# A change to a kernel

A Trainium2 kernel in raw Bass. Each change is traced through the code before it is run; then its result is given, and at the end why.

## The kernel

This version passes the check below.

~~~python
from contextlib import ExitStack
import concourse.bass as bass
from concourse import mybir
from concourse.bass import IndirectOffsetOnAxis
P = 128
QUAD = 32
NQ = P // QUAD
def slots(features):
    return -(-features // NQ)
def dlrm_tower(nc, dense_t, ids, tables, w1p, w2, small, y):
    fp32 = mybir.dt.float32
    ALU = mybir.AluOpType
    ACT = mybir.ActivationFunctionType
    F = len(tables)
    D = tables[0].shape[1]
    B = ids.shape[0]
    TILES = B // P
    DENSE = dense_t.shape[0]
    JQ = slots(F)
    H1, H2 = w2.shape
    C1, C2 = H1 // P, H2 // P
    GF = 3
    GROUPS = F // GF
    FOURS = P // NQ
    CHUNK = 8
    CHUNKS = FOURS // CHUNK
    with ExitStack() as ctx:
        def sb(name, shape, dt=fp32):
            return ctx.enter_context(nc.sbuf_tensor(name, shape, dt))
        def pb(name, shape):
            return ctx.enter_context(nc.psum_tensor(name, shape, fp32))
        def sem(name):
            return ctx.enter_context(nc.semaphore(name))
        ids_sb = sb("ids_sb", [P, TILES, F], mybir.dt.int32)
        ident = sb("ident", [P, P])
        rows = sb("rows", [P, TILES, F, D])
        emb_t = sb("emb_t", [D, 2, FOURS, NQ, QUAD])
        pairs = sb("pairs", [P, 2, JQ, P])
        w1_sb = sb("w1_sb", [P, JQ, H1])
        w2_sb = sb("w2_sb", [P, C1, H2])
        small_sb = sb("small_sb", [P, C1 + 2 * C2])
        b1_sb, b2_sb, w3_sb = small_sb[:, :C1], small_sb[:, C1:C1 + C2], small_sb[:, C1 + C2:]
        h1 = sb("h1", [P, C1, P])
        h2 = sb("h2", [P, C2, P])
        y_sb = sb("y_sb", [1, B])
        rows_t_ps = [pb(f"rows_t_ps{k}", [P, 512]) for k in range(2)]
        gram_ps = [pb(f"gram_ps{k}", [P, CHUNK, P]) for k in range(2)]
        h1_ps = pb("h1_ps", [P, C1, P])
        h2_ps = pb("h2_ps", [P, 512])
        y_ps = h2_ps[0:1, C2 * P:(C2 + 1) * P]
        ids_in = sem("ids_in")
        dense_in = sem("dense_in")
        w1_in = sem("w1_in")
        w2_in = sem("w2_in")
        small_in = sem("small_in")
        ident_clear = sem("ident_clear")
        ident_ready = sem("ident_ready")
        gathered = [[sem(f"gathered_{t}_{g}") for g in range(GROUPS)] for t in range(TILES)]
        padded = sem("padded")
        rows_transposed = sem("rows_transposed")
        emb_t_ready = sem("emb_t_ready")
        gram_done = sem("gram_done")
        pairs_by_dve = sem("pairs_by_dve")
        pairs_by_act = sem("pairs_by_act")
        h1_done = sem("h1_done")
        h1_ready = sem("h1_ready")
        h2_done = sem("h2_done")
        h2_ready = sem("h2_ready")
        y_done = sem("y_done")
        y_ready = sem("y_ready")
        y_out = sem("y_out")
        DVE_MOVES = [(q, r) for q in (0, 1) for r in range(NQ)]
        ACT_MOVES = [(q, r) for q in (2, 3) for r in range(NQ)]
        def move_pairs(t, c, q, r):
            first = 1 if r == 0 else 0
            n = (F - 1 - r) // NQ + 1 - first
            j0 = r + NQ * first
            grams = gram_ps[(t * CHUNKS + c) % 2]
            src = grams[QUAD * q:QUAD * (q + 1), :, QUAD * q + j0:QUAD * q + j0 + NQ * (n - 1) + 1:NQ]
            s0 = QUAD * q + CHUNK * c
            dst = pairs[QUAD * r:QUAD * (r + 1), t % 2, first:first + n, s0:s0 + CHUNK]
            return dst, src.rearrange("p s j -> p j s")
        block = ctx.enter_context(nc.Block())
        @block.sync
        def _(sp):
            sp.dma_start(ids_sb[:], ids.rearrange("(t p) f -> p t f", p=P)).then_inc(ids_in, 16)
            sp.dma_start(small_sb[:], small).then_inc(small_in, 16)
            sp.dma_start(w1_sb[:], w1p.rearrange("s p n -> p s n")).then_inc(w1_in, 16)
            sp.dma_start(w2_sb[:], w2.rearrange("(c p) n -> p c n", p=P)).then_inc(w2_in, 16)
            sp.wait_ge(padded, 1)
            for t in range(TILES):
                if t >= 2:
                    sp.wait_ge(h1_done, t - 1)
                    sp.wait_ge(dense_in, 16 * t)
                sp.dma_start(pairs[0:DENSE, t % 2, 0, :], dense_t[:, t * P:(t + 1) * P]).then_inc(dense_in, 16)
            sp.wait_ge(y_ready, TILES)
            sp.dma_start(y, y_sb[:]).then_inc(y_out, 16)
            sp.wait_ge(y_out, 16)
        @block.gpsimd
        def _(pool):
            nc.gpsimd.memset(ident[:], 0.0).then_inc(ident_clear, 1)
            pool.wait_ge(ident_clear, 1)
            nc.gpsimd.affine_select(out=ident[:], in_=ident[:], compare_op=ALU.not_equal, fill=1.0, base=0,
                                    pattern=[[-1, P]], channel_multiplier=1).then_inc(ident_ready, 1)
            pool.wait_ge(ids_in, 16)
            for t in range(TILES):
                for f in range(F):
                    nc.gpsimd.indirect_dma_start(
                        rows[:, t, f, :], None, tables[f],
                        IndirectOffsetOnAxis(ap=ids_sb[:, t, f:f + 1], axis=0),
                    ).then_inc(gathered[t][f // GF], 16)
        @block.tensor
        def _(pe):
            for t in range(TILES):
                for g in range(GROUPS):
                    n = t * GROUPS + g
                    pe.wait_ge(gathered[t][g], 16 * GF)
                    if n == 0:
                        pe.wait_ge(ident_ready, 1)
                    if n >= 2:
                        pe.wait_ge(emb_t_ready, n - 1)
                    for k in range(GF):
                        last = nc.tensor.transpose(rows_t_ps[n % 2][:, k * P:(k + 1) * P],
                                                   rows[:, t, g * GF + k, :], ident[:])
                    last.then_inc(rows_transposed, 1)
                pe.wait_ge(emb_t_ready, GROUPS * (t + 1))
                if t == 0:
                    pe.wait_ge(padded, 1)
                for c in range(CHUNKS):
                    n = t * CHUNKS + c
                    if n >= 2:
                        pe.wait_ge(pairs_by_dve, n - 1)
                        pe.wait_ge(pairs_by_act, n - 1)
                    for s in range(CHUNK):
                        four = emb_t[:, t % 2, c * CHUNK + s, :, :]
                        last = nc.tensor.matmul(gram_ps[n % 2][:, s, :], four.rearrange("d q f -> d (q f)"),
                                                four.rearrange("d q f -> d (q f)"), start=True, stop=True)
                    last.then_inc(gram_done, 1)
                pe.wait_ge(pairs_by_dve, CHUNKS * (t + 1))
                pe.wait_ge(pairs_by_act, CHUNKS * (t + 1))
                pe.wait_ge(dense_in, 16 * (t + 1) if t >= 2 else 32)
                if t == 0:
                    pe.wait_ge(w1_in, 16)
                else:
                    pe.wait_ge(h1_ready, t)
                for c in range(C1):
                    for s in range(JQ):
                        last = nc.tensor.matmul(h1_ps[:, c, :], w1_sb[:, s, c * P:(c + 1) * P],
                                                pairs[:, t % 2, s, :], start=(s == 0), stop=(s == JQ - 1))
                last.then_inc(h1_done, 1)
                pe.wait_ge(h1_ready, t + 1)
                if t == 0:
                    pe.wait_ge(w2_in, 16)
                    pe.wait_ge(small_in, 16)
                else:
                    pe.wait_ge(y_ready, t)
                for c in range(C2):
                    for k in range(C1):
                        last = nc.tensor.matmul(h2_ps[:, c * P:(c + 1) * P], w2_sb[:, k, c * P:(c + 1) * P],
                                                h1[:, k, :], start=(k == 0), stop=(k == C1 - 1))
                last.then_inc(h2_done, 1)
                pe.wait_ge(h2_ready, t + 1)
                for k in range(C2):
                    last = nc.tensor.matmul(y_ps, w3_sb[:, k:k + 1], h2[:, k, :],
                                            start=(k == 0), stop=(k == C2 - 1))
                last.then_inc(y_done, 1)
        @block.vector
        def _(dve):
            nc.vector.memset(emb_t[:, :, :, :, F:QUAD], 0.0)
            nc.vector.memset(pairs[:, :, 0, :], 0.0)
            nc.vector.memset(pairs[:, :, JQ - 1, :], 0.0).then_inc(padded, 1)
            dve.wait_ge(padded, 1)
            for t in range(TILES):
                if t >= 2:
                    dve.wait_ge(gram_done, CHUNKS * (t - 1))
                for g in range(GROUPS):
                    n = t * GROUPS + g
                    dve.wait_ge(rows_transposed, n + 1)
                    dst = emb_t[:, t % 2, :, :, g * GF:(g + 1) * GF].rearrange("d s q f -> d f q s")
                    src = rows_t_ps[n % 2][:, 0:GF * P].rearrange("d (f q s) -> d f q s", f=GF, q=NQ)
                    nc.vector.tensor_copy(dst, src).then_inc(emb_t_ready, 1)
                if t >= 2:
                    dve.wait_ge(h1_done, t - 1)
                for c in range(CHUNKS):
                    dve.wait_ge(gram_done, t * CHUNKS + c + 1)
                    for q, r in DVE_MOVES:
                        dst, src = move_pairs(t, c, q, r)
                        last = nc.vector.tensor_copy(dst, src)
                    last.then_inc(pairs_by_dve, 1)
        @block.scalar
        def _(act):
            act.wait_ge(padded, 1)
            act.wait_ge(small_in, 16)
            for t in range(TILES):
                if t >= 2:
                    act.wait_ge(h1_done, t - 1)
                for c in range(CHUNKS):
                    act.wait_ge(gram_done, t * CHUNKS + c + 1)
                    for q, r in ACT_MOVES:
                        dst, src = move_pairs(t, c, q, r)
                        last = nc.scalar.copy(dst, src)
                    last.then_inc(pairs_by_act, 1)
                act.wait_ge(h1_done, t + 1)
                if t >= 1:
                    act.wait_ge(h2_done, t)
                for c in range(C1):
                    last = nc.scalar.activation(h1[:, c, :], h1_ps[:, c, :], ACT.Relu, bias=b1_sb[:, c:c + 1])
                last.then_inc(h1_ready, 1)
                act.wait_ge(h2_done, t + 1)
                if t >= 1:
                    act.wait_ge(y_done, t)
                for c in range(C2):
                    last = nc.scalar.activation(h2[:, c, :], h2_ps[:, c * P:(c + 1) * P], ACT.Relu,
                                                bias=b2_sb[:, c:c + 1])
                last.then_inc(h2_ready, 1)
                act.wait_ge(y_done, t + 1)
                nc.scalar.copy(y_sb[:, t * P:(t + 1) * P], y_ps).then_inc(y_ready, 1)
def kernel(**inputs):
    import numpy as np
    import concourse.bacc as bacc
    from concourse.bass_utils import run_bass_kernel_spmd
    F = inputs["ids"].shape[1]
    w1 = np.asarray(inputs["W_top1"])
    w1p = np.zeros((slots(F), NQ, QUAD, w1.shape[1]), w1.dtype)
    i, j = np.triu_indices(F, k=1)
    w1p[j // NQ, j % NQ, i] = w1[:len(i)]
    w1p[0, 0, :w1.shape[0] - len(i)] = w1[len(i):]
    laid = {"dense_t": np.ascontiguousarray(np.asarray(inputs["dense_ctx"]).T),
            "ids": np.ascontiguousarray(inputs["ids"]),
            **{f"tbl_{f}": np.ascontiguousarray(inputs[f"tbl_{f}"]) for f in range(F)},
            "w1p": w1p.reshape(slots(F), P, -1),
            "w2": np.ascontiguousarray(inputs["W_top2"]),
            "small": np.concatenate([np.asarray(inputs[k]).reshape(-1, P)
                                     for k in ("b_top1", "b_top2", "W_top3")]).T.copy()}
    nc = bacc.Bacc("TRN2", target_bir_lowering=False, num_devices=1)
    ap = {k: nc.dram_tensor(k + "_dram", v.shape, mybir.dt.from_np(v.dtype), kind="ExternalInput").ap()
          for k, v in laid.items()}
    B = laid["ids"].shape[0]
    y = nc.dram_tensor("y_dram", (1, B), mybir.dt.float32, kind="ExternalOutput").ap()
    dlrm_tower(nc, ap["dense_t"], ap["ids"], [ap[f"tbl_{f}"] for f in range(F)], ap["w1p"], ap["w2"],
               ap["small"], y)
    r = run_bass_kernel_spmd(nc, [{k + "_dram": v for k, v in laid.items()}], core_ids=[0])
    return r.results[0]["y_dram"].reshape(B, 1)
~~~

## The check

Each version is built for the chip and then run in the instruction-level simulator with its race detector on. The run must end, and the outputs must be finite and agree with the reference within bounds. A version can fail by a data race, a semaphore race, a deadlock, NaN or inf, wrong values, a read of memory that it has not written, or a refusal by the build. The simulator fills memory that was never written with NaN and refuses most reads of bytes that still belong to an earlier tile.

## Change 1, to the kernel above

~~~diff
--- before.py
+++ after.py
@@ -5,13 +5,22 @@
 P = 128
 QUAD = 32
 NQ = P // QUAD
+HOT_ROWS = 1000
+HOT_MAX = 8
+HOT_PARTS = 125
+def feature_order(table_rows):
+    hot = [f for f, v in enumerate(table_rows) if v == HOT_ROWS][:HOT_MAX]
+    return hot + [f for f in range(len(table_rows)) if f not in hot], len(hot)
 def slots(features):
     return -(-features // NQ)
-def dlrm_tower(nc, dense_t, ids, tables, w1p, w2, small, y):
+def dlrm_tower(nc, dense_t, ids, hot_ids, tables, w1p, w2, small, y):
     fp32 = mybir.dt.float32
+    fp32r = mybir.dt.float32r
+    i32 = mybir.dt.int32
     ALU = mybir.AluOpType
     ACT = mybir.ActivationFunctionType
     F = len(tables)
+    ORDER, HOT = feature_order([tb.shape[0] for tb in tables])
     D = tables[0].shape[1]
     B = ids.shape[0]
     TILES = B // P
@@ -19,11 +28,21 @@
     JQ = slots(F)
     H1, H2 = w2.shape
     C1, C2 = H1 // P, H2 // P
-    GF = 3
-    GROUPS = F // GF
-    FOURS = P // NQ
-    CHUNK = 8
-    CHUNKS = FOURS // CHUNK
+    HC = HOT_ROWS // HOT_PARTS
+    GROUPS = [list(range(a, min(a + 4, F))) for a in range(HOT, F, 4)]
+    NG = len(GROUPS)
+    SETS = P // NQ
+    WHOLE = [dict(j0=1, j1=F, sets=8, stride=P)]
+    CUT = 20
+    SPLIT = [dict(j0=1, j1=CUT, sets=8, stride=P), dict(j0=CUT, j1=F, sets=16, stride=QUAD)]
+    def parts(t):
+        return SPLIT if t == TILES - 1 else WHOLE
+    def chunks(t, part):
+        n = sum(SETS // x["sets"] for u in range(t) for x in parts(u))
+        n += sum(SETS // x["sets"] for x in parts(t)[:parts(t).index(part)])
+        return [(n + k, k * part["sets"]) for k in range(SETS // part["sets"])]
+    def chunks_before(t):
+        return sum(SETS // x["sets"] for u in range(t) for x in parts(u))
     with ExitStack() as ctx:
         def sb(name, shape, dt=fp32):
             return ctx.enter_context(nc.sbuf_tensor(name, shape, dt))
@@ -31,10 +50,18 @@
             return ctx.enter_context(nc.psum_tensor(name, shape, fp32))
         def sem(name):
             return ctx.enter_context(nc.semaphore(name))
-        ids_sb = sb("ids_sb", [P, TILES, F], mybir.dt.int32)
+        ids_sb = sb("ids_sb", [P, TILES, F], i32)
         ident = sb("ident", [P, P])
-        rows = sb("rows", [P, TILES, F, D])
-        emb_t = sb("emb_t", [D, 2, FOURS, NQ, QUAD])
+        hot_row_i = sb("hot_row_i", [P, HC], i32)
+        hot_row = sb("hot_row", [P, HC])
+        hot_ids_sb = sb("hot_ids_sb", [HOT_PARTS, HOT, B], i32)
+        table = sb("table", [HOT_PARTS, 2, HC, D])
+        table_hi = sb("table_hi", [HOT_PARTS, 2, HC, D], fp32r)
+        table_lo = sb("table_lo", [HOT_PARTS, 2, HC, D], fp32r)
+        RING = 8
+        onehot = sb("onehot", [HOT_PARTS, RING, B], fp32r)
+        rows = sb("rows", [P, TILES, F - HOT, D])
+        emb_t = sb("emb_t", [D, TILES, SETS, NQ, QUAD])
         pairs = sb("pairs", [P, 2, JQ, P])
         w1_sb = sb("w1_sb", [P, JQ, H1])
         w2_sb = sb("w2_sb", [P, C1, H2])
@@ -44,21 +71,30 @@
         h2 = sb("h2", [P, C2, P])
         y_sb = sb("y_sb", [1, B])
         rows_t_ps = [pb(f"rows_t_ps{k}", [P, 512]) for k in range(2)]
-        gram_ps = [pb(f"gram_ps{k}", [P, CHUNK, P]) for k in range(2)]
+        gram_ps = [pb(f"gram_ps{k}", [P, 1024]) for k in range(2)]
         h1_ps = pb("h1_ps", [P, C1, P])
         h2_ps = pb("h2_ps", [P, 512])
         y_ps = h2_ps[0:1, C2 * P:(C2 + 1) * P]
         ids_in = sem("ids_in")
+        hot_ids_in = [sem(f"hot_ids_in{k}") for k in range(2)]
+        table_in = [sem(f"table_in{k}") for k in range(2)]
         dense_in = sem("dense_in")
         w1_in = sem("w1_in")
         w2_in = sem("w2_in")
         small_in = sem("small_in")
         ident_clear = sem("ident_clear")
         ident_ready = sem("ident_ready")
-        gathered = [[sem(f"gathered_{t}_{g}") for g in range(GROUPS)] for t in range(TILES)]
+        hot_row_made = sem("hot_row_made")
+        hot_row_ready = sem("hot_row_ready")
+        table_hi_ready = sem("table_hi_ready")
+        table_lo_ready = sem("table_lo_ready")
+        onehot_ready = sem("onehot_ready")
+        onehot_used = sem("onehot_used")
+        hot_moved = sem("hot_moved")
+        gathered = [[sem(f"gathered_{t}_{g}") for g in range(NG)] for t in range(TILES)]
         padded = sem("padded")
         rows_transposed = sem("rows_transposed")
-        emb_t_ready = sem("emb_t_ready")
+        rows_moved = sem("rows_moved")
         gram_done = sem("gram_done")
         pairs_by_dve = sem("pairs_by_dve")
         pairs_by_act = sem("pairs_by_act")
@@ -69,84 +105,142 @@
         y_done = sem("y_done")
         y_ready = sem("y_ready")
         y_out = sem("y_out")
-        DVE_MOVES = [(q, r) for q in (0, 1) for r in range(NQ)]
-        ACT_MOVES = [(q, r) for q in (2, 3) for r in range(NQ)]
-        def move_pairs(t, c, q, r):
-            first = 1 if r == 0 else 0
-            n = (F - 1 - r) // NQ + 1 - first
-            j0 = r + NQ * first
-            grams = gram_ps[(t * CHUNKS + c) % 2]
-            src = grams[QUAD * q:QUAD * (q + 1), :, QUAD * q + j0:QUAD * q + j0 + NQ * (n - 1) + 1:NQ]
-            s0 = QUAD * q + CHUNK * c
-            dst = pairs[QUAD * r:QUAD * (r + 1), t % 2, first:first + n, s0:s0 + CHUNK]
-            return dst, src.rearrange("p s j -> p j s")
+        HOT_LAG = HOT - NG
+        def move_pairs(engine_copy, t, part, n, s0, quadrants):
+            nj = part["j1"] - part["j0"]
+            grams = gram_ps[n % 2][:, 0:part["sets"] * part["stride"]].rearrange("p (s x) -> p s x",
+                                                                                  x=part["stride"])
+            for q in quadrants:
+                for r in range(NQ):
+                    first = part["j0"] + (r - part["j0"]) % NQ
+                    count = len(range(first, part["j1"], NQ))
+                    x0 = q * nj + first - part["j0"]
+                    src = grams[QUAD * q:QUAD * (q + 1), :, x0:x0 + NQ * (count - 1) + 1:NQ]
+                    a = QUAD * q + s0
+                    dst = pairs[QUAD * r:QUAD * (r + 1), t % 2, first // NQ:first // NQ + count,
+                                a:a + part["sets"]]
+                    last = engine_copy(dst, src.rearrange("p s j -> p j s"))
+            return last
+        DVE_QUADRANTS, ACT_QUADRANTS = (0, 1), (2, 3)
+        def move_rows(engine_copy, t, g):
+            places = GROUPS[g]
+            k = len(places)
+            n = t * NG + g
+            dst = emb_t[:, t, :, :, places[0]:places[0] + k].rearrange("d s q f -> d f q s")
+            src = rows_t_ps[n % 2][:, 0:k * P].rearrange("d (f q s) -> d f q s", f=k, q=NQ)
+            engine_copy(dst, src).then_inc(rows_moved, 1)
         block = ctx.enter_context(nc.Block())
         @block.sync
         def _(sp):
             sp.dma_start(ids_sb[:], ids.rearrange("(t p) f -> p t f", p=P)).then_inc(ids_in, 16)
+            def load_table(h):
+                if h >= 2:
+                    sp.wait_ge(table_hi_ready, h - 1)
+                    sp.wait_ge(table_lo_ready, h - 1)
+                sp.dma_start(table[:, h % 2], tables[ORDER[h]].rearrange("(p c) d -> p c d", c=HC)
+                             ).then_inc(table_in[h % 2], 16)
+            load_table(0)
+            sp.dma_start(hot_ids_sb[:, 0, :], hot_ids[0:1, :].to_broadcast([HOT_PARTS, B])
+                         ).then_inc(hot_ids_in[0], 16)
+            sp.dma_start(hot_ids_sb[:, 1:, :].rearrange("p h b -> p (h b)"),
+                         hot_ids[1:, :].rearrange("(o h) b -> o (h b)", o=1).to_broadcast(
+                             [HOT_PARTS, (HOT - 1) * B])).then_inc(hot_ids_in[1], 16)
+            load_table(1)
             sp.dma_start(small_sb[:], small).then_inc(small_in, 16)
+            sp.wait_ge(padded, 1)
+            for t in range(2):
+                sp.dma_start(pairs[0:DENSE, t, 0, :], dense_t[:, t * P:(t + 1) * P]).then_inc(dense_in, 16)
+            for h in range(2, HOT):
+                load_table(h)
             sp.dma_start(w1_sb[:], w1p.rearrange("s p n -> p s n")).then_inc(w1_in, 16)
             sp.dma_start(w2_sb[:], w2.rearrange("(c p) n -> p c n", p=P)).then_inc(w2_in, 16)
-            sp.wait_ge(padded, 1)
-            for t in range(TILES):
-                if t >= 2:
-                    sp.wait_ge(h1_done, t - 1)
-                    sp.wait_ge(dense_in, 16 * t)
+            for t in range(2, TILES):
+                sp.wait_ge(h1_done, t - 1)
+                sp.wait_ge(dense_in, 16 * t)
                 sp.dma_start(pairs[0:DENSE, t % 2, 0, :], dense_t[:, t * P:(t + 1) * P]).then_inc(dense_in, 16)
             sp.wait_ge(y_ready, TILES)
             sp.dma_start(y, y_sb[:]).then_inc(y_out, 16)
             sp.wait_ge(y_out, 16)
         @block.gpsimd
         def _(pool):
+            nc.gpsimd.iota(hot_row_i[:], pattern=[[1, HC]], base=0, channel_multiplier=HC
+                           ).then_inc(hot_row_made, 1)
             nc.gpsimd.memset(ident[:], 0.0).then_inc(ident_clear, 1)
             pool.wait_ge(ident_clear, 1)
             nc.gpsimd.affine_select(out=ident[:], in_=ident[:], compare_op=ALU.not_equal, fill=1.0, base=0,
                                     pattern=[[-1, P]], channel_multiplier=1).then_inc(ident_ready, 1)
             pool.wait_ge(ids_in, 16)
             for t in range(TILES):
-                for f in range(F):
-                    nc.gpsimd.indirect_dma_start(
-                        rows[:, t, f, :], None, tables[f],
-                        IndirectOffsetOnAxis(ap=ids_sb[:, t, f:f + 1], axis=0),
-                    ).then_inc(gathered[t][f // GF], 16)
+                for g in range(NG):
+                    for place in GROUPS[g]:
+                        f = ORDER[place]
+                        nc.gpsimd.indirect_dma_start(
+                            rows[:, t, place - HOT, :], None, tables[f],
+                            IndirectOffsetOnAxis(ap=ids_sb[:, t, f:f + 1], axis=0),
+                        ).then_inc(gathered[t][g], 16)
         @block.tensor
         def _(pe):
+            def transpose_rows(t, g):
+                n = t * NG + g
+                pe.wait_ge(gathered[t][g], 16 * len(GROUPS[g]))
+                if n >= 2:
+                    pe.wait_ge(rows_moved, n - 1)
+                for k, place in enumerate(GROUPS[g]):
+                    last = nc.tensor.transpose(rows_t_ps[n % 2][:, k * P:(k + 1) * P],
+                                               rows[:, t, place - HOT, :], ident[:])
+                last.then_inc(rows_transposed, 1)
+            pe.wait_ge(ident_ready, 1)
+            for h in range(HOT):
+                pe.wait_ge(table_lo_ready, h + 1)
+                if h >= 2:
+                    pe.wait_ge(hot_moved, h - 1)
+                for c in range(HC):
+                    n = h * HC + c
+                    pe.wait_ge(onehot_ready, n + 1)
+                    for part in (table_hi, table_lo):
+                        last = nc.tensor.matmul(gram_ps[h % 2][:, 0:B], part[:, h % 2, c, :], onehot[:, n % RING, :],
+                                                start=(c == 0 and part is table_hi),
+                                                stop=(c == HC - 1 and part is table_lo))
+                    last.then_inc(onehot_used, 1)
+                if h >= HOT_LAG:
+                    transpose_rows(0, h - HOT_LAG)
+            pe.wait_ge(hot_moved, HOT)
+            pe.wait_ge(padded, 1)
             for t in range(TILES):
-                for g in range(GROUPS):
-                    n = t * GROUPS + g
-                    pe.wait_ge(gathered[t][g], 16 * GF)
-                    if n == 0:
-                        pe.wait_ge(ident_ready, 1)
-                    if n >= 2:
-                        pe.wait_ge(emb_t_ready, n - 1)
-                    for k in range(GF):
-                        last = nc.tensor.transpose(rows_t_ps[n % 2][:, k * P:(k + 1) * P],
-                                                   rows[:, t, g * GF + k, :], ident[:])
-                    last.then_inc(rows_transposed, 1)
-                pe.wait_ge(emb_t_ready, GROUPS * (t + 1))
-                if t == 0:
-                    pe.wait_ge(padded, 1)
-                for c in range(CHUNKS):
-                    n = t * CHUNKS + c
-                    if n >= 2:
-                        pe.wait_ge(pairs_by_dve, n - 1)
-                        pe.wait_ge(pairs_by_act, n - 1)
-                    for s in range(CHUNK):
-                        four = emb_t[:, t % 2, c * CHUNK + s, :, :]
-                        last = nc.tensor.matmul(gram_ps[n % 2][:, s, :], four.rearrange("d q f -> d (q f)"),
-                                                four.rearrange("d q f -> d (q f)"), start=True, stop=True)
-                    last.then_inc(gram_done, 1)
-                pe.wait_ge(pairs_by_dve, CHUNKS * (t + 1))
-                pe.wait_ge(pairs_by_act, CHUNKS * (t + 1))
-                pe.wait_ge(dense_in, 16 * (t + 1) if t >= 2 else 32)
-                if t == 0:
-                    pe.wait_ge(w1_in, 16)
-                else:
-                    pe.wait_ge(h1_ready, t)
-                for c in range(C1):
-                    for s in range(JQ):
-                        last = nc.tensor.matmul(h1_ps[:, c, :], w1_sb[:, s, c * P:(c + 1) * P],
-                                                pairs[:, t % 2, s, :], start=(s == 0), stop=(s == JQ - 1))
+                if t >= 1:
+                    for g in range(NG):
+                        if GROUPS[g][0] < parts(t)[0]["j1"]:
+                            transpose_rows(t, g)
+                for part in parts(t):
+                    late = [g for g in range(NG) if part["j0"] <= GROUPS[g][0] and part is not parts(t)[0]]
+                    for g in late:
+                        transpose_rows(t, g)
+                    pe.wait_ge(rows_moved, t * NG + sum(g[0] < part["j1"] for g in GROUPS))
+                    nj = part["j1"] - part["j0"]
+                    for n, s0 in chunks(t, part):
+                        if n >= 2:
+                            pe.wait_ge(pairs_by_dve, n - 1)
+                            pe.wait_ge(pairs_by_act, n - 1)
+                        for s in range(part["sets"]):
+                            four = emb_t[:, t, s0 + s, :, :]
+                            a = s * part["stride"]
+                            last = nc.tensor.matmul(gram_ps[n % 2][:, a:a + NQ * nj],
+                                                    four.rearrange("d q f -> d (q f)"),
+                                                    four[:, :, part["j0"]:part["j1"]], start=True, stop=True)
+                        last.then_inc(gram_done, 1)
+                    pe.wait_ge(pairs_by_dve, chunks(t, part)[-1][0] + 1)
+                    pe.wait_ge(pairs_by_act, chunks(t, part)[-1][0] + 1)
+                    if part is parts(t)[0]:
+                        pe.wait_ge(dense_in, 16 * max(t + 1, 2))
+                        if t == 0:
+                            pe.wait_ge(w1_in, 16)
+                        else:
+                            pe.wait_ge(h1_ready, t)
+                    for c in range(C1):
+                        for s in range(part["j0"] // NQ, slots(part["j1"])):
+                            last = nc.tensor.matmul(h1_ps[:, c, :], w1_sb[:, s, c * P:(c + 1) * P],
+                                                    pairs[:, t % 2, s, :], start=(s == 0 and c == 0),
+                                                    stop=(s == JQ - 1), skip_group_check=True)
                 last.then_inc(h1_done, 1)
                 pe.wait_ge(h1_ready, t + 1)
                 if t == 0:
@@ -166,40 +260,74 @@
                 last.then_inc(y_done, 1)
         @block.vector
         def _(dve):
-            nc.vector.memset(emb_t[:, :, :, :, F:QUAD], 0.0)
-            nc.vector.memset(pairs[:, :, 0, :], 0.0)
-            nc.vector.memset(pairs[:, :, JQ - 1, :], 0.0).then_inc(padded, 1)
-            dve.wait_ge(padded, 1)
+            dve.wait_ge(hot_row_made, 1)
+            nc.vector.tensor_copy(hot_row[:], hot_row_i[:]).then_inc(hot_row_ready, 1)
+            dve.wait_ge(hot_row_ready, 1)
+            for h in range(HOT):
+                dve.wait_ge(hot_ids_in[min(h, 1)], 16)
+                for c in range(HC):
+                    n = h * HC + c
+                    if n >= RING:
+                        dve.wait_ge(onehot_used, n - RING + 1)
+                    nc.vector.tensor_scalar(onehot[:, n % RING, :], hot_ids_sb[:, h, :],
+                                            hot_row[0:HOT_PARTS, c:c + 1], None, ALU.is_equal
+                                            ).then_inc(onehot_ready, 1)
+                    if c == 0:
+                        dve.wait_ge(table_hi_ready, h + 1)
+                        nc.vector.tensor_tensor(table_lo[:, h % 2], table[:, h % 2],
+                                                table_hi[:, h % 2].bitcast(fp32), ALU.subtract
+                                                ).then_inc(table_lo_ready, 1)
+                if h == 0:
+                    nc.vector.memset(emb_t[:, :, :, :, F:QUAD].rearrange("d t s q f -> d (t s q) f"), 0.0)
+                    nc.vector.memset(pairs[:, :, 0, :], 0.0)
+                    nc.vector.memset(pairs[:, :, JQ - 1, :], 0.0).then_inc(padded, 1)
+                    dve.wait_ge(padded, 1)
             for t in range(TILES):
                 if t >= 2:
-                    dve.wait_ge(gram_done, CHUNKS * (t - 1))
-                for g in range(GROUPS):
-                    n = t * GROUPS + g
-                    dve.wait_ge(rows_transposed, n + 1)
-                    dst = emb_t[:, t % 2, :, :, g * GF:(g + 1) * GF].rearrange("d s q f -> d f q s")
-                    src = rows_t_ps[n % 2][:, 0:GF * P].rearrange("d (f q s) -> d f q s", f=GF, q=NQ)
-                    nc.vector.tensor_copy(dst, src).then_inc(emb_t_ready, 1)
-                if t >= 2:
                     dve.wait_ge(h1_done, t - 1)
-                for c in range(CHUNKS):
-                    dve.wait_ge(gram_done, t * CHUNKS + c + 1)
-                    for q, r in DVE_MOVES:
-                        dst, src = move_pairs(t, c, q, r)
-                        last = nc.vector.tensor_copy(dst, src)
-                    last.then_inc(pairs_by_dve, 1)
+                for part in parts(t):
+                    if t >= 1:
+                        for g in range(NG):
+                            lo = 0 if part is parts(t)[0] else part["j0"]
+                            if lo <= GROUPS[g][0] < part["j1"]:
+                                dve.wait_ge(rows_transposed, t * NG + g + 1)
+                                move_rows(nc.vector.tensor_copy, t, g)
+                    for n, s0 in chunks(t, part):
+                        dve.wait_ge(gram_done, n + 1)
+                        move_pairs(nc.vector.tensor_copy, t, part, n, s0, DVE_QUADRANTS
+                                   ).then_inc(pairs_by_dve, 1)
         @block.scalar
         def _(act):
-            act.wait_ge(padded, 1)
+            for h in range(HOT):
+                act.wait_ge(table_in[h % 2], 16 * (h // 2 + 1))
+                if h >= 2:
+                    act.wait_ge(onehot_used, HC * (h - 1))
+                nc.scalar.copy(table_hi[:, h % 2], table[:, h % 2]).then_inc(table_hi_ready, 1)
+                if h == 0:
+                    act.wait_ge(padded, 1)
+                if h >= 1:
+                    act_move_hot = h - 1
+                    act.wait_ge(onehot_used, HC * h)
+                    nc.scalar.copy(emb_t[:, :, :, :, act_move_hot].rearrange("d t s q -> d t q s"),
+                                   gram_ps[act_move_hot % 2][:, 0:B].rearrange("d (t q s) -> d t q s", t=TILES, q=NQ)
+                                   ).then_inc(hot_moved, 1)
+                    if act_move_hot >= HOT_LAG:
+                        act.wait_ge(rows_transposed, act_move_hot - HOT_LAG + 1)
+                        move_rows(nc.scalar.copy, 0, act_move_hot - HOT_LAG)
+            act.wait_ge(onehot_used, HC * HOT)
+            nc.scalar.copy(emb_t[:, :, :, :, HOT - 1].rearrange("d t s q -> d t q s"),
+                           gram_ps[(HOT - 1) % 2][:, 0:B].rearrange("d (t q s) -> d t q s", t=TILES, q=NQ)
+                           ).then_inc(hot_moved, 1)
+            act.wait_ge(rows_transposed, NG)
+            move_rows(nc.scalar.copy, 0, NG - 1)
             act.wait_ge(small_in, 16)
             for t in range(TILES):
                 if t >= 2:
                     act.wait_ge(h1_done, t - 1)
-                for c in range(CHUNKS):
-                    act.wait_ge(gram_done, t * CHUNKS + c + 1)
-                    for q, r in ACT_MOVES:
-                        dst, src = move_pairs(t, c, q, r)
-                        last = nc.scalar.copy(dst, src)
-                    last.then_inc(pairs_by_act, 1)
+                for part in parts(t):
+                    for n, s0 in chunks(t, part):
+                        act.wait_ge(gram_done, n + 1)
+                        move_pairs(nc.scalar.copy, t, part, n, s0, ACT_QUADRANTS).then_inc(pairs_by_act, 1)
                 act.wait_ge(h1_done, t + 1)
                 if t >= 1:
                     act.wait_ge(h2_done, t)
@@ -220,13 +348,18 @@
     import concourse.bacc as bacc
     from concourse.bass_utils import run_bass_kernel_spmd
     F = inputs["ids"].shape[1]
+    order, hot = feature_order([inputs[f"tbl_{f}"].shape[0] for f in range(F)])
     w1 = np.asarray(inputs["W_top1"])
     w1p = np.zeros((slots(F), NQ, QUAD, w1.shape[1]), w1.dtype)
+    pair_row = np.zeros((F, F), int)
     i, j = np.triu_indices(F, k=1)
-    w1p[j // NQ, j % NQ, i] = w1[:len(i)]
+    pair_row[i, j] = pair_row[j, i] = np.arange(len(i))
+    w1p[j // NQ, j % NQ, i] = w1[pair_row[np.asarray(order)[i], np.asarray(order)[j]]]
     w1p[0, 0, :w1.shape[0] - len(i)] = w1[len(i):]
+    ids = np.asarray(inputs["ids"])
     laid = {"dense_t": np.ascontiguousarray(np.asarray(inputs["dense_ctx"]).T),
-            "ids": np.ascontiguousarray(inputs["ids"]),
+            "ids": np.ascontiguousarray(ids),
+            "hot_ids": np.ascontiguousarray(ids.T[order[:hot]]),
             **{f"tbl_{f}": np.ascontiguousarray(inputs[f"tbl_{f}"]) for f in range(F)},
             "w1p": w1p.reshape(slots(F), P, -1),
             "w2": np.ascontiguousarray(inputs["W_top2"]),
@@ -237,7 +370,7 @@
           for k, v in laid.items()}
     B = laid["ids"].shape[0]
     y = nc.dram_tensor("y_dram", (1, B), mybir.dt.float32, kind="ExternalOutput").ap()
-    dlrm_tower(nc, ap["dense_t"], ap["ids"], [ap[f"tbl_{f}"] for f in range(F)], ap["w1p"], ap["w2"],
-               ap["small"], y)
+    dlrm_tower(nc, ap["dense_t"], ap["ids"], ap["hot_ids"], [ap[f"tbl_{f}"] for f in range(F)], ap["w1p"],
+               ap["w2"], ap["small"], y)
     r = run_bass_kernel_spmd(nc, [{k + "_dram": v for k, v in laid.items()}], core_ids=[0])
     return r.results[0]["y_dram"].reshape(B, 1)
~~~

### Trace

1. Diff in order.
- Constants and `feature_order`: up to 8 tables of 1000 rows come first; `hot_ids` is a new input.
- `GROUPS`, `WHOLE`, `SPLIT`, `CUT = 20`: row groups of four, and a last tile whose gram is cut by j.
- Buffers: `hot_row_i`, `hot_row`, `hot_ids_sb`, `table`, `table_hi`, `table_lo`, `onehot`; `rows` shrinks; `emb_t` becomes `[D, TILES, SETS, NQ, QUAD]`; `gram_ps` becomes `[P, 1024]`.
- Semaphores: `hot_ids_in`, `table_in`, `table_hi_ready`, `table_lo_ready`, `onehot_ready`, `onehot_used`, `hot_moved`, `rows_moved`, `hot_row_*`.
- `move_pairs` and `move_rows`: new gram column layout.
- SP: table loads, broadcast ids, reordered dense and weight loads.
- Pool: `iota`, and gathers only for cold tables.
- PE: one-hot matmuls, interleaved transposes, partial grams, h1 accumulated over parts.
- DVE: one-hots, `table_lo`, memsets, row moves for t >= 1.
- ACT: `table_hi`, hot moves, row moves for t = 0.
- Host: `w1p` reordered by `order`.

2. Sizes. The printed code gives no input shapes. The old `GROUPS = F // GF` with GF = 3, and the new 32-column stride for `NQ * (F - 20)`, suit F = 27 or 24. The old transpose output uses all of `rows_t_ps[...][:, ...]`, so D = 128. `gram_ps[h % 2][:, 0:B]` in one bank needs B <= 512. The hand run takes F = 27, B = 512, TILES = 4, HOT = 8: groups start at 8, 12, 16, 20, 24, NG = 5 and HOT_LAG = 3.

3. Space. PSUM holds 2 + 4 + 1 + 1 = 8 banks if C1 = 4. In SBUF, `emb_t` takes 65536 bytes, `rows` 38912, `hot_ids_sb` 16384, `onehot` 16384 and the three table buffers 24576. With `pairs` 7168, w1 14336 at H1 = 512 and the small remainder, the total is near 194 KB, against about 213 KB usable. It fits under these shapes.

4. Can the one-hot phase lock? ACT h=0 copies hi, then waits `padded`. DVE h=0 needs hi >= 1 and no ring slot, so it reaches the memsets. At h=1, DVE n=8 waits `onehot_used` 1, which PE supplies after lo >= 1. At h=2, SP reloads slot 0 after hi >= 1 and lo >= 1. ACT waits `onehot_used` 8 before overwriting `table_hi[:, 0]`, and DVE's n=16 wait for 9 covers `table_lo`. At h=7, PE waits `hot_moved` 6, which ACT gives in its h=6 trip after `onehot_used` 48. No cycle appears.

5. Can `gram_ps` collide in that phase? PE h waits `hot_moved` h-1, so bank set h%2 has been emptied. ACT reads the other set meanwhile. The first real gram follows `pe.wait_ge(hot_moved, HOT)`. Closed.

6. Are the first transposes matched? PE h=3..7 issues groups 0..4 of tile 0. ACT moves groups 0..3 in trips h=4..7, and group 4 after the loop. PE at group 2 waits `rows_moved` 1, at group 4 waits 3; both are supplied one ACT trip earlier.

7. `rows_moved` has two incrementing engines. PE waits for 5 before tile 0's grams, and DVE adds only after `rows_transposed` 6, which PE raises later. ACT's five increments therefore precede DVE's first. The two `table_in` semaphores also have their successive loads ordered through hi.

8. One-hot values. `iota` gives 8p + c and the table is loaded as `(p c) d`, so the rows match. `table_hi` plus `table_lo` splits the value. The Trainium skill does not say how float32r multiplies. K is 125, matching both operands.

9. Gram layout, tile 0. rhs is `four[:, :, 1:27]`, 104 columns in (q, j-1) order at a = 128s. A destination ends at 384 + 104 = 488 within a bank. `move_pairs` for r=0 starts at first = 4, slot 1, count 6; for r=1, first = 1, slot 0, count 7. `x0 = q*26 + first - 1` agrees.

10. Does `start=(s == 0 and c == 0)` spoil h1? The Trainium skill's page on PSUM (Partial Sum Buffer) says that the first-matmul flag clears the bits of the whole 2 KiB bank on the written quadrants, and that a later matmul overwrites where the bit is clear. For c=1..3 the s=0 matmul overwrites. The split part then accumulates slots 5 and 6. This is sound.

11. Middle tile, t=2. All five groups are transposed, with n = 10..14. `rows_moved` reaches 15 before the first gram. The unused places 27..31 were cleared by `emb_t[:, :, :, :, F:QUAD]`. Every place 0..31 is written before the read.

12. Last tile, t=3, part 0. PE transposes only groups where `GROUPS[g][0] < parts(t)[0]["j1"]`, that is 8, 12 and 16 < 20, and waits `rows_moved` 15 + 3 = 18. DVE moves those three. Hot moves filled places 0..7, so places 0..19 are ready. What does the gram read? rhs is `four[:, :, 1:20]`, which is covered. The stationary operand is `four.rearrange("d q f -> d (q f)")`, all 32 places of each quadrant. Who wrote `emb_t[:, 3, :, :, 20:27]`?

13. The memset covers only 27..31. Hot moves cover 0..7. Groups 3 and 4 are moved by DVE in part 1, after `rows_transposed` 19 and 20, and PE raises those only in the `late` loop, after part 0's grams and h1 matmuls. The buffer is indexed by `t` directly, so no earlier tile left values there as a `t % 2` slot would have. Places 20..26 of tile 3 are read before anything wrote them. For F = 24 the same holds for places 20..23.

14. Do the bytes matter? Those lhsT columns give gram rows 32q + 20..26. `move_pairs` copies all 32 rows of each quadrant into `pairs[QUAD * r:QUAD * (r + 1), ...]`. The matching `w1p` rows are zero for i >= j, but NaN times zero is NaN, so h1 and y for the last 128 samples would be spoiled too. No line masks the rows.

15. Is the late write also a race? DVE writes places 20..26 after a transpose that follows the grams on PE. The skill's tensor engine page says that matmuls complete in program order, so that write is ordered after the read.

16. Remaining places: `dense_in` waits 32, 32, 48, 64 match the issued loads. The three-dimensional rhs against a flat output has equal counts, 4 × 26 = 104; the builder's shape check is not printed.

17. Forecast: the certain fault is the last tile's first gram reading unwritten `emb_t` places 20 to F-1 as stationary data. It is met at the first chunk of part 0, before any output exists. NaN downstream is its consequence, so the unwritten read ranks first and NaN second. No earlier deadlock or race was found.

Verdict before the run: it reads memory that it has not written, or goes out of bounds (chance of passing: 4 in 100).

### Result

The version read memory that it had not written, or went out of bounds.

~~~text
RuntimeError: Attempt to read data for sbuf tensor emb_t (id: 16) accessed memory that's partially uninitialized
~~~

## Trying a fix

Step 13 already found this: the partially uninitialized `emb_t` (id: 16) is tile 3's stationary operand, whose places 20 to 26 are unwritten in part 0 at the traced F = 27. Starting the existing memset at `CUT` supplies finite values and keeps the split.

~~~diff
--- before.py
+++ after.py
@@ -279,5 +279,5 @@
                                                 ).then_inc(table_lo_ready, 1)
                 if h == 0:
-                    nc.vector.memset(emb_t[:, :, :, :, F:QUAD].rearrange("d t s q f -> d (t s q) f"), 0.0)
+                    nc.vector.memset(emb_t[:, :, :, :, CUT:QUAD].rearrange("d t s q f -> d (t s q) f"), 0.0)
                     nc.vector.memset(pairs[:, :, 0, :], 0.0)
                     nc.vector.memset(pairs[:, :, JQ - 1, :], 0.0).then_inc(padded, 1)
~~~

Every place is now written before part 0 reads it; the zeros meet zero `w1p` rows. `padded` orders the memset before the row moves on ACT and DVE, and `gram_done` puts the late moves after part 0's reads. No space or count changes. The remaining risk is a fault hidden behind this read: the partial h1 accumulation or the float32r values. A pass is likely. Chance of passing: 87 in 100.

The patched version passed the check.

The pass confirms that the unwritten read is gone and that, in this check, it hid no further fault; the patched version was not run on a chip. The patch cures the fault: real embeddings replace the zeros before the second part reads them. It adds no wait and keeps the split. It gives up a narrower memset, since places `CUT` to F-1 of the earlier tiles are also cleared, though those tiles move every group before their Grams.

## Why change 1 failed

The rule that decides is the check's own: memory that was never written is NaN and may as a rule not be read as an operand of a plain matmul. Whatever a shortened wait leaves out of either matmul operand must therefore have been written some other way, as the patch's memset does. In the passing kernel `pe.wait_ge(emb_t_ready, GROUPS * (t + 1))` put every group before the Grams.

On a chip (not run), those Gram rows have i of at least 20 and j at most 19, so their `w1p` rows are zero. Finite leftovers vanish, but NaN or inf would spoil the last tile, so harm is unclear.

The trace in hindsight. Steps 12 and 13 decided it, and step 14 rightly follows the bytes into zero `w1p` rows. Step 15 reaches the right order from the transposes; the text of the fix names a second ground, DVE's own wait on `gram_done` for each chunk of part 0.

Steps 2 and 3 rest on shapes that are not printed (F = 27, B = 512, H1 = 512). Step 8 left float32r arithmetic open, and step 16 left open the builder's check of the three-dimensional moving operand. The patched version's pass settles, for this check, the space, the operand shapes, the precision, and the absence of a reported race or deadlock. The fault itself does not depend on F = 27; step 13 also covers F = 24.

To carry over. When a matmul is split so that it can start before all data has arrived, compare the full extent of both operands, stationary as well as moving, with what the shortened wait and any earlier initialisation guarantee. Do this especially where a reused slot has become a fresh one per tile.
